# Causal relative-position attention followed by a routed expert layer

A Trainium2 kernel in raw Bass, and a series of changes to it. Each change is traced through the code, then its result is given.

The first block works through B batch items, and its loops, Pool's apart, take two per trip. The sync queue moves inputs and spills through DRAM, the tensor engine computes projections, scores, transposes and outputs, and the scalar and vector engines evacuate PSUM. Item n's attention runs beside the projections of item n + 1 and the normalisation, output projection and residual of item n - 1. The one PSUM bank `XB` serves all projections in turn, while buffers such as `xTb` and `qbd` alternate by `par`. A second block, `experts`, layer-normalises `R`, routes its tokens and adds the expert outputs back chunk by chunk. Counting semaphores order the queues against each other: each wait names a cumulative number of increments.

## The inputs

The reference program's inputs, by name, type and shape:

~~~text
L0_attn_x: float32 [16, 256, 128]
L0_attn_Wattn: float32 [128, 384]
L0_attn_battn: float32 [384]
L0_attn_Wproj: float32 [128, 128]
L0_attn_bproj: float32 [128]
L0_attn_embk: float32 [128, 8]
L0_attn_embv: float32 [128, 8]
L0_ffn_Wg_s: float32 [256, 128]
L0_ffn_Wu_s: float32 [256, 128]
L0_ffn_Wd_s: float32 [128, 256]
L0_ffn_Wg: float32 [8, 256, 128]
L0_ffn_Wu: float32 [8, 256, 128]
L0_ffn_Wd: float32 [8, 128, 256]
L0_ffn_Wr: float32 [8, 128]
L0_ffn_rb: float32 [8]
~~~

## The kernel

This version passes the check below. Parts that the changes do not touch are left out, as marked.

~~~python
from contextlib import ExitStack
import concourse.bass as bass
from concourse import mybir
ALU = mybir.AluOpType
ACT = mybir.ActivationFunctionType
AX = mybir.AxisListType
F32 = mybir.dt.float32
F16 = mybir.dt.float16
BF16 = mybir.dt.bfloat16
P = 128
EPS = 1e-5
def attention_and_experts(nc, x, xT, Wqkv, bq, bk, bv, Wp, bp, ekrev, evrev, Wup, Wdn, WrT, rb,
                          ident_in, m8_in, mh_in, sel8_in, causal_in, tri_in, out):
    B, T, C = x.shape
    H = 16
    D = C // H
    REL = T - P
    G = T // 8
    PAIRS = G // 2
    SCALE = 1.0 / float(D) ** 0.5
    E1 = Wup.shape[2]
    E = E1 - 1
    I = Wup.shape[3]
    TILES = B * T // P
    assert C == P and T == 2 * P and D == 8 and I == 2 * P and REL == P
    outer = ExitStack()
    with outer:
        def sem(name):
            return outer.enter_context(nc.semaphore(name))
        def keep(name, shape, dt):
            return outer.enter_context(nc.sbuf_tensor(name, shape, dt))
        R = keep("R", [P, TILES, C], F32)
        wup32 = keep("wup32", [P, 2, E1, I], F32)
        wdn32 = keep("wdn32", [P, E1, 2, C], F32)
        wr32 = keep("wr32", [P, E], F32)
        rb_bc = keep("rb_bc", [P, E], F32)
        ident = keep("ident", [P, P], F32)
        eps_col = keep("eps_col", [P, 1], F32)
        tri = keep("tri", [P, E, E], F32)
        moe_weights_in = sem("moe_weights_in")
        const_in = sem("const_in")
        att = ExitStack()
        with att:
            def sb(name, shape, dt):
                return att.enter_context(nc.sbuf_tensor(name, shape, dt))
# ... lines 46 to 50 left out
            bv_bc = sb("bv_bc", [P, C], F32)
            bp_bc = sb("bp_bc", [P, C], F32)
            m8 = sb("m8", [P, P], F16)
            mh = sb("mh", [P, P], F16)
            sel8 = sb("sel8", [P, P], BF16)
            causal = sb("causal", [P, 24], BF16)
            ESW = T + 8
            ek32 = sb("ek32", [P, ESW], F32)
            ekh = sb("ekh", [P, ESW], F16)
            ekl = sb("ekl", [P, ESW], F16)
            ev = sb("ev", [P, T, D], F32)
            evw = sb("evw", [P, 2, 16, 8, D], F32)
            xTb = [sb(f"xTb{i}", [P, T], F32) for i in range(2)]
            xb = sb("xb", [P, 2, C], F32)
            qs = sb("qs", [P, 2, T], F16)
            qbd = [sb(f"qbd{i}", [P, 2, G, P], F16) for i in range(2)]
            q2rep = sb("q2rep", [P, H, T], F16)
            q2 = [sb(f"q2_{i}", [P, G, P], F16) for i in range(2)]
            kf = sb("kf", [P, T], F32)
            khi = [sb(f"khi{i}", [P, T], F16) for i in range(2)]
            klo = [sb(f"klo{i}", [P, T], F16) for i in range(2)]
            v1 = [sb(f"v1_{i}", [P, 2, H, 32], F32) for i in range(2)]
            nmax = sb("nmax", [P, G], F32)
            WB = [P * (g // (G // 2) + 1) for g in range(G)]
            PB = [sum(WB[:g]) for g in range(G)]
# ... lines 76 to 78 left out
            z1 = sb("z1", [P, H // 4, T], F32)
            z2 = sb("z2", [P, H, 8, 16], F32)
            yT1 = sb("yT1", [P, T], F32)
            yT2 = sb("yT2", [P, T], F32)
            den = sb("den", [P, T], F32)
            ysum = sb("ysum", [P, T], F32)
            rden = sb("rden", [P, T], F32)
            yT = sb("yT", [P, T], F32)
            xpb = sb("xpb", [P, 2, C], F32)
            S = [att.enter_context(nc.psum_tensor(f"S{i}", [P, 512], F32)) for i in range(4)]
            TB = [att.enter_context(nc.psum_tensor(f"TB{i}", [P, 512], F32)) for i in range(3)]
            XB = att.enter_context(nc.psum_tensor("XB", [P, 512], F32))
            qd = [nc.dram_tensor(f"qd{i}", [2, H, D, T], F16, kind="Internal").ap() for i in range(2)]
            y1d = [nc.dram_tensor(f"y1d{i}", [H, D, T], F32, kind="Internal").ap() for i in range(2)]
            dnd = [nc.dram_tensor(f"dnd{i}", [H, D, T], F32, kind="Internal").ap() for i in range(2)]
            y2d = [nc.dram_tensor(f"y2d{i}", [H, D, T], F32, kind="Internal").ap() for i in range(2)]
            early_in = sem("early_in")
            zeroed = sem("zeroed")
            ek_ready = sem("ek_ready")
            bks_ready = sem("bks_ready")
            xT_in = [sem("xT_in0"), sem("xT_in1")]
            xb_in = sem("xb_in")
            qk_ready = sem("qk_ready")
            hi_done = sem("hi_done")
            qlo_done = sem("qlo_done")
            kf_done = sem("kf_done")
            klo_done = sem("klo_done")
            v_ready = sem("v_ready")
            v_done = sem("v_done")
            qbd_done = sem("qbd_done")
            evw_ready = sem("evw_ready")
# ... lines 110 to 120 left out
            y_out_v = sem("y_out_v")
            y_spill = sem("y_spill")
            y_back = sem("y_back")
            ysum_done = sem("ysum_done")
            rden_done = sem("rden_done")
            yT_done = sem("yT_done")
            xpb_done = sem("xpb_done")
            proj_ready = sem("proj_ready")
            r_done = sem("r_done")
            GROUPS = []
            for q in range(4):
                for blk in range(1 + q // 2):
                    GROUPS += [(8 * q, blk), (8 * q + 4, blk)]
            NG = len(GROUPS)
            OF_STRIP = [[k for k, (g, _) in enumerate(GROUPS) if g // 8 == q] for q in range(4)]
            Y_SPILLS = 8 + 16
            def pair_out_waits(eng, n):
                if not (isinstance(n, int) and n == 0):
                    eng.wait_ge(y_out_a, n * 3)
                    eng.wait_ge(y_out_v, n * 3)
            def group_out_wait(eng, n, k):
                if k >= 3:
                    if (k - 3) % 2 == 0:
                        eng.wait_ge(tr_out_a, n * 6 + (k - 3) // 2 + 1)
                    else:
                        eng.wait_ge(tr_out_v, n * 6 + (k - 3) // 2 + 1)
                elif not (isinstance(n, int) and n == 0):
                    kk = NG + k - 3
                    if kk % 2 == 0:
                        eng.wait_ge(tr_out_a, n * 6 - 6 + kk // 2 + 1)
                    else:
                        eng.wait_ge(tr_out_v, n * 6 - 6 + kk // 2 + 1)
            block = att.enter_context(nc.Block())
            @block.sync
            def _(sp):
                def load_xT(m, par):
                    sp.dma_start(xTb[par][:, :], xT[:, bass.ds(m * T, T)]).then_inc(xT_in[par], 16)
                def load_xb(n):
                    sp.dma_start(xb[:, :, :], x[bass.ds(n, 1), :, :].rearrange(
                        "o (i p) c -> p (o i) c", p=P)).then_inc(xb_in, 16)
                def spill_q(m, par):
                    sp.wait_ge(qlo_done, m + 1)
                    sp.dma_start(qd[par].rearrange("a h d t -> (h d) a t"), qs[:, :, :]).then_inc(q_spill, 16)
                def spread_q(m, par):
                    sp.wait_ge(q_spill, m * 16 + 16)
                    if not (isinstance(m, int) and m == 0):
                        sp.wait_ge(q2_done, m)
                    for a in range(2):
                        for t in range(8):
                            r = 64 * a + D * t
                            sp.dma_start(q2rep[r:r + D, :, :],
                                         qd[par][a].rearrange("h d t -> d h t")).then_inc(q2rep_in, 16)
                def spill_y(n, par):
                    sp.wait_ge(y_out_a, n * 3 + 3)
                    sp.wait_ge(y_out_v, n * 3 + 3)
                    for hq in range(4):
                        for dst, r in ((y1d, 0), (dnd, D)):
                            sp.dma_start(dst[par].rearrange("(j q) d t -> q d j t", q=4)[hq],
                                         z1[32 * hq + r:32 * hq + r + D, :, :]).then_inc(y_spill, 16)
                    for half in range(2):
                        for r in range(8):
                            row, tt = 64 * half + D * r, 7 - r
                            at = P * half + 16 * tt
                            sp.dma_start(y2d[par].rearrange("h d t -> d h t")[:, :, at:at + 16],
                                         z2[row:row + D, :, tt, :]).then_inc(y_spill, 16)
                def back_y(n, par):
                    sp.wait_ge(y_spill, (n + 1) * (16 * Y_SPILLS))
                    sp.wait_ge(yT_done, n + 1)
                    for dst, src in ((yT1, y1d), (den, dnd), (yT2, y2d)):
                        sp.dma_start(dst[:, :], src[par].rearrange("h d t -> (h d) t")).then_inc(y_back, 16)
                def step(n, par, first=False, last=False):
                    if not last:
                        if not first:
                            sp.wait_ge(v_ready, n)
                        load_xT(n + 1, 1 - par)
                    if not first:
                        sp.wait_ge(xpb_done, n)
                    load_xb(n)
                    if not first:
                        spill_y(n - 1, 1 - par)
                    if not last:
                        spill_q(n + 1, 1 - par)
                    if not first:
                        back_y(n - 1, 1 - par)
                    if not last:
                        spread_q(n + 1, 1 - par)
                load_xT(0, 0)
                sp.dma_start(wqkv[:, :], Wqkv).then_inc(early_in, 16)
                sp.dma_start(bq_col[:, :], bq).then_inc(early_in, 16)
                sp.dma_start(bk_col[:, :], bk).then_inc(early_in, 16)
                sp.dma_start(bv_bc[:, :], bv.partition_broadcast(P)).then_inc(early_in, 16)
                spill_q(0, 0)
                spread_q(0, 0)
                step(0, 0, first=True)
                with sp.Fori(0, B // 2 - 1, 1) as i:
                    step(i * 2 + 1, 1)
                    step(i * 2 + 2, 0)
                step(B - 1, 1, last=True)
                spill_y(B - 1, 1)
                back_y(B - 1, 1)
            @block.gpsimd
            def _(pool):
                for dst, src in ((m8, m8_in), (mh, mh_in), (sel8, sel8_in), (causal, causal_in), (ident, ident_in),
                                 (wp, Wp)):
                    pool.dma_start(dst[:, :], src).then_inc(const_in, 16)
                for a in range(2):
                    for t in range(8):
                        r = 64 * a + D * t
                        pool.dma_start(ek32[r:r + D, :], ekrev[:, 7 - t:7 - t + ESW]).then_inc(const_in, 16)
                pool.dma_start(ev[:, :, :].rearrange("p y d -> p (y d)"),
                               bass.AP(evrev.tensor, evrev.offset, [[D, P], [1, T * D]])).then_inc(const_in, 16)
                pool.dma_start(bp_bc[:, :], bp.partition_broadcast(P)).then_inc(const_in, 16)
                pool.dma_start(wup32[:, :, :, :], Wup).then_inc(moe_weights_in, 16)
                pool.dma_start(wdn32[:, :, :, :], Wdn).then_inc(moe_weights_in, 16)
                pool.dma_start(wr32[:, :], WrT).then_inc(moe_weights_in, 16)
                pool.dma_start(rb_bc[:, :], rb.partition_broadcast(P)).then_inc(moe_weights_in, 16)
                pool.dma_start(tri[:, :, :].rearrange("p a b -> p (a b)"), tri_in).then_inc(moe_weights_in, 16)
                nc.gpsimd.memset(prob[:, :], 0.0).then_inc(zeroed, 1)
                pool.wait_ge(const_in, CONSTS)
                def step(n):
                    pool.wait_ge(xb_in, n * 16 + 16)
                    pool.wait_ge(r_done, n + 1)
                    nc.gpsimd.tensor_tensor(xpb[:, :, :], xb[:, :, :], bp_bc[:, :].unsqueeze(1).broadcast_to([P, 2, C]),
                                            ALU.add).then_inc(xpb_done, 1)
                with pool.Fori(0, B, 1) as n:
                    step(n)
            @block.tensor
            def _(pe):
                def project_qk(m, par, halfm):
                    pe.wait_ge(xT_in[par], halfm * 16 + 16)
                    if not (isinstance(m, int) and m < 2):
                        pe.wait_ge(r_done, m - 1)
                    nc.tensor.matmul(XB[:, 0:T], wqkv[:, 0:C], xTb[par][:, :], start=True, stop=True)
                    nc.tensor.matmul(XB[:, T:2 * T], wqkv[:, C:2 * C], xTb[par][:, :], start=True,
                                     stop=True).then_inc(qk_ready, 1)
                def project_v(m, par):
                    pe.wait_ge(kf_done, m + 1)
                    nc.tensor.matmul(XB[:, 0:C], xTb[par][:, 0:P], wqkv[:, 2 * C:3 * C], start=True, stop=True)
                    nc.tensor.matmul(XB[:, C:2 * C], xTb[par][:, P:T], wqkv[:, 2 * C:3 * C], start=True,
                                     stop=True).then_inc(v_ready, 1)
                def project_out(n, m):
                    pe.wait_ge(yT_done, n + 2)
                    pe.wait_ge(v_done, m)
                    nc.tensor.matmul(XB[:, 0:C], yT[:, 0:P], wp[:, :], start=True, stop=True)
                    nc.tensor.matmul(XB[:, C:2 * C], yT[:, P:T], wp[:, :], start=True,
                                     stop=True).then_inc(proj_ready, 1)
                def scores(n, par, pairs):
                    for j in pairs:
                        bank = S[j % 4]
                        if j >= 4:
                            pe.wait_ge(exp_done, n * PAIRS + j - 3)
# ... lines 272 to 287 left out
                def turn(n, groups):
                    for k in groups:
                        g0, blk = GROUPS[k]
                        pe.wait_ge(exp_done, n * PAIRS + g0 // 2 + 2)
                        group_out_wait(pe, n, k)
                        for i in range(4):
                            at = PB[g0 + i] + P * blk
                            last = nc.tensor.transpose(TB[k % 3][:, P * i:P * i + P], prob[:, at:at + P],
                                                       ident[:, :])
                        last.then_inc(tr_ready, 1)
                def bank_free(n, k):
                    if k >= 4:
                        if k % 2 == 0:
                            pe.wait_ge(y_out_a, n * 3 + (k - 4) // 2 + 1)
                        else:
                            pe.wait_ge(y_out_v, n * 3 + (k - 4) // 2 + 1)
                def outputs(n, par):
# ... lines 305 to 323 left out
                    for k in range(2, 6):
# ... lines 325 to 333 left out
                        last.then_inc(y_ready, 1)
                def step(n, par, halfm, first=False, last=False):
                    pe.wait_ge(qbd_done, n * 2 + 2)
                    pe.wait_ge(klo_done, n + 1)
                    pe.wait_ge(q2_done, n + 1)
                    pe.wait_ge(v_done, n + 1)
                    if not last:
                        project_qk(n + 1, 1 - par, halfm)
                    pair_out_waits(pe, n)
                    scores(n, par, range(0, 4))
                    if not last:
                        project_v(n + 1, 1 - par)
                    scores(n, par, range(4, 8))
                    turn(n, OF_STRIP[0])
                    scores(n, par, range(8, 12))
                    turn(n, OF_STRIP[1])
                    scores(n, par, range(12, 14))
                    if not first:
                        project_out(n - 1, n + 1 if last else n + 2)
                    turn(n, OF_STRIP[2])
                    scores(n, par, range(14, 16))
                    turn(n, OF_STRIP[3])
                    outputs(n, par)
# ... lines 357 to 361 left out
                pe.wait_ge(evw_ready, 2)
                pe.wait_ge(zeroed, ZEROS)
                step(0, 0, 0, first=True)
                with pe.Fori(0, B // 2 - 1, 1) as i:
# ... lines 366 to 370 left out
            def _(act):
                def split_hi(m, par):
                    act.wait_ge(qk_ready, m + 1)
                    if not (isinstance(m, int) and m == 0):
                        act.wait_ge(qbd_done, m * 2)
                        act.wait_ge(q_spill, m * 16)
                    nc.scalar.activation(qs[:, 0, :], XB[:, 0:T], ACT.Identity, bias=bq_col[:, 0:1])
                    nc.scalar.activation(khi[par][:, :], XB[:, T:2 * T], ACT.Identity, bias=bks_col[:, 0:1],
                                         scale=SCALE).then_inc(hi_done, 1)
                def exps(n, pairs):
                    for j in pairs:
                        act.wait_ge(max_done, n * PAIRS + j + 1)
                        W2 = 16 * (j + 1)
                        for a in range(2):
                            g = 2 * j + a
                            last = nc.scalar.activation(prob[:, PB[g]:PB[g] + W2], S[j % 4][:, 256 * a:256 * a + W2],
                                                        ACT.Exp, bias=nmax[:, g:g + 1])
                        last.then_inc(exp_done, 1)
                def turned(n, groups):
                    for k in groups:
                        if k % 2 == 0:
                            g0, blk = GROUPS[k]
                            act.wait_ge(tr_ready, n * NG + k + 1)
                            dst = pt1[:, P * (g0 - G // 2):P * (g0 - G // 2) + 512] if blk else \
                                pt0[:, P * g0:P * g0 + 512]
                            nc.scalar.activation(dst, TB[k % 3][:, :], ACT.Copy).then_inc(tr_out_a, 1)
                def step(n, par, first=False, last=False):
                    if not last:
                        split_hi(n + 1, 1 - par)
                    exps(n, range(0, 8))
                    turned(n, OF_STRIP[0])
                    exps(n, range(8, 12))
                    turned(n, OF_STRIP[1])
                    exps(n, range(12, 14))
                    turned(n, OF_STRIP[2])
                    exps(n, range(14, 16))
                    turned(n, OF_STRIP[3])
                    if not first:
                        act.wait_ge(y_spill, n * (16 * Y_SPILLS))
                    act.wait_ge(y_ready, n * 6 + 1)
                    nc.scalar.activation(z1[:, 0:2, :], S[0][:, :], ACT.Copy).then_inc(y_out_a, 1)
                    for k in (2, 4):
                        act.wait_ge(y_ready, n * 6 + k + 1)
                        j0 = 4 * (k - 2)
                        nc.scalar.activation(z2[:, :, :, j0:j0 + 4].rearrange("p h t j -> p j t h"),
                                             S[k % 4][:, :].rearrange("p (j t h) -> p j t h", j=4, t=8),
                                             ACT.Copy).then_inc(y_out_a, 1)
                act.wait_ge(early_in, 64)
                act.wait_ge(bks_ready, 1)
                split_hi(0, 0)
                act.wait_ge(zeroed, ZEROS)
                step(0, 0, first=True)
                with act.Fori(0, B // 2 - 1, 1) as i:
                    step(i * 2 + 1, 1)
                    step(i * 2 + 2, 0)
                step(B - 1, 1, last=True)
            @block.vector
            def _(dve):
                def split_lo(m, par):
                    dve.wait_ge(hi_done, m + 1)
                    nc.vector.scalar_tensor_tensor(out=qs[:, 1, :], in0=XB[:, 0:T], scalar=bq_col[:, 0:1],
                                                   in1=qs[:, 0, :], op0=ALU.add, op1=ALU.subtract).then_inc(qlo_done, 1)
                    if not (isinstance(m, int) and m == 0):
                        dve.wait_ge(klo_done, m)
                    nc.vector.tensor_scalar(kf[:, :], XB[:, T:2 * T], bk_col[:, 0:1], SCALE, ALU.add,
                                            ALU.mult).then_inc(kf_done, 1)
                    dve.wait_ge(kf_done, m + 1)
                    nc.vector.tensor_tensor(klo[par][:, :], kf[:, :], khi[par][:, :],
                                            ALU.subtract).then_inc(klo_done, 1)
                def take_v(m, par):
                    dve.wait_ge(v_ready, m + 1)
                    nc.vector.tensor_tensor(v1[par][:, :, :, 0:D],
                                            XB[:, 0:2 * C].rearrange("p (b h d) -> p b h d", b=2, h=H),
                                            bv_bc[:, :].rearrange("p (h d) -> p h d", h=H).unsqueeze(1)
                                            .broadcast_to([P, 2, H, D]), ALU.add).then_inc(v_done, 1)
                def mask_q2(m, par):
                    dve.wait_ge(q2rep_in, (m + 1) * (16 * 16))
                    nc.vector.tensor_tensor(q2[par][:, :, :].rearrange("p g (h t) -> p g h t", h=H),
                                            q2rep[:, :, :].rearrange("p h (g t) -> p g h t", t=8),
                                            m8[:, :].rearrange("p (h t) -> p h t", h=H).unsqueeze(1)
                                            .broadcast_to([P, G, H, 8]), ALU.mult).then_inc(q2_done, 1)
                def mask_q(m, par):
                    dve.wait_ge(qlo_done, m + 1)
                    for a in range(2):
                        nc.vector.tensor_tensor(qbd[par][:, a, :, :].rearrange("p g (h t) -> p g h t", h=H),
                                                qs[:, a, :].rearrange("p (g t) -> p g t", t=8).unsqueeze(2)
                                                .broadcast_to([P, G, H, 8]),
                                                mh[:, :].rearrange("p (h t) -> p h t", h=H).unsqueeze(1)
                                                .broadcast_to([P, G, H, 8]), ALU.mult).then_inc(qbd_done, 1)
                def maxima(n, pairs):
                    for j in pairs:
                        W2 = 16 * (j + 1)
                        dve.wait_ge(score_ready, n * PAIRS + j + 1)
                        nc.vector.tensor_reduce(nmax[:, 2 * j:2 * j + 2],
                                                S[j % 4][:, :].rearrange("p (a w) -> p a w", a=2)[:, :, 0:W2],
                                                AX.X, ALU.max, negate=True).then_inc(max_done, 1)
                def turned(n, groups):
                    for k in groups:
                        if k % 2:
                            g0, blk = GROUPS[k]
                            dve.wait_ge(tr_ready, n * NG + k + 1)
                            dst = pt1[:, P * (g0 - G // 2):P * (g0 - G // 2) + 512] if blk else \
                                pt0[:, P * g0:P * g0 + 512]
                            nc.vector.tensor_copy(dst, TB[k % 3][:, :]).then_inc(tr_out_v, 1)
                def normalise(n):
                    dve.wait_ge(y_back, n * 48 + 48)
                    nc.vector.tensor_tensor(ysum[:, :], yT1[:, :], yT2[:, :], ALU.add).then_inc(ysum_done, 1)
                    nc.vector.reciprocal(rden[:, :], den[:, :]).then_inc(rden_done, 1)
                    dve.wait_ge(ysum_done, n + 1)
                    dve.wait_ge(rden_done, n + 1)
                    nc.vector.tensor_tensor(yT[:, :], ysum[:, :], rden[:, :], ALU.mult).then_inc(yT_done, 1)
                def residual(n):
                    dve.wait_ge(proj_ready, n + 1)
                    dve.wait_ge(xpb_done, n + 1)
                    nc.vector.tensor_tensor(R[:, bass.ds(n * 2, 2), :], XB[:, 0:2 * C].rearrange("p (i c) -> p i c", i=2),
                                            xpb[:, :, :], ALU.add).then_inc(r_done, 1)
                def step(n, par, first=False, last=False):
                    if not last:
                        split_lo(n + 1, 1 - par)
                    maxima(n, range(0, 4))
                    if not last:
                        take_v(n + 1, 1 - par)
                    maxima(n, range(4, 8))
                    turned(n, OF_STRIP[0])
                    if not last:
                        mask_q(n + 1, 1 - par)
                    maxima(n, range(8, 12))
                    if not first:
                        normalise(n - 1)
                    turned(n, OF_STRIP[1])
                    maxima(n, range(12, 14))
                    if not first:
                        residual(n - 1)
                    turned(n, OF_STRIP[2])
                    maxima(n, range(14, 16))
                    if not last:
                        mask_q2(n + 1, 1 - par)
                    turned(n, OF_STRIP[3])
                    if not first:
                        dve.wait_ge(y_spill, n * (16 * Y_SPILLS))
                    dve.wait_ge(y_ready, n * 6 + 2)
                    nc.vector.tensor_copy(z1[:, 2:4, :], S[1][:, :].rearrange("p (j t) -> p j t", j=2)).then_inc(y_out_v, 1)
                    for k in (3, 5):
                        dve.wait_ge(y_ready, n * 6 + k + 1)
                        j0 = 4 * (k - 2)
                        nc.vector.tensor_copy(z2[:, :, :, j0:j0 + 4].rearrange("p h t j -> p j t h"),
                                              S[k % 4][:, :].rearrange("p (j t h) -> p j t h", j=4, t=8)).then_inc(y_out_v, 1)
                for par in range(2):
                    nc.vector.memset(v1[par][:, :, :, D:32], 1.0).then_inc(zeroed, 1)
                nc.vector.memset(eps_col[:, :], EPS).then_inc(r_done, 1)
                nc.vector.memset(yT[:, :], 0.0).then_inc(yT_done, 1)
                nc.vector.memset(ekl[64:P, :], 0.0).then_inc(zeroed, 1)
                dve.wait_ge(early_in, 64)
                nc.vector.tensor_scalar(bks_col[:, :], bk_col[:, :], SCALE, None, ALU.mult).then_inc(bks_ready, 1)
                split_lo(0, 0)
                take_v(0, 0)
                dve.wait_ge(const_in, CONSTS)
                nc.vector.tensor_copy(ekh[:, :], ek32[:, :]).then_inc(ek_ready, 1)
                dve.wait_ge(ek_ready, 1)
                nc.vector.tensor_tensor(ekl[0:64, :], ek32[0:64, :], ekh[0:64, :], ALU.subtract).then_inc(ek_ready, 1)
# ... lines 531 to 534 left out
                mask_q2(0, 0)
                step(0, 0, first=True)
                with dve.Fori(0, B // 2 - 1, 1) as i:
                    step(i * 2 + 1, 1)
                    step(i * 2 + 2, 0)
                step(B - 1, 1, last=True)
                normalise(B - 1)
                residual(B - 1)
        experts(nc, sem, E, E1, I, TILES, R, wup32, wdn32, wr32, rb_bc, ident, eps_col, tri,
                moe_weights_in, out)
CONSTS = 16 * (6 + 16 + 2)
ZEROS = 1 + 3
def experts(nc, sem, E, E1, I, TILES, R, wup32, wdn32, wr32, rb_bc, ident, eps_col, tri,
            moe_weights_in, out):
    C = P
    CH = 4
    NCH = TILES // CH
    TOK = CH * P
    ctx = ExitStack()
    with ctx:
        def sb(name, shape, dt):
            return ctx.enter_context(nc.sbuf_tensor(name, shape, dt))
        def ps(name):
            return ctx.enter_context(nc.psum_tensor(name, [P, 512], F32))
        stats = sb("lnstats", [P, TILES, 6], F32)
        mv = sb("mv", [P, TILES, 2], F32)
        mv2 = sb("mv2", [P, TILES, 2], F32)
# ... lines 562 to 564 left out
        rstd2 = sb("rstd2", [P, TILES], F32)
        wuph = sb("wuph", [P, 2, E1, I], F16)
        wupl = sb("wupl", [P, 2, E1, I], F16)
        wrh = sb("wrh", [P, E], F16)
        wrl = sb("wrl", [P, E], F16)
# ... lines 570 to 576 left out
        rank = sb("rank", [P, TILES, E], F32)
        cw = sb("cw", [P, TILES, E1], F32)
        sg = [sb(f"sg{i}", [P, TOK], F32) for i in range(3)]
        hid = [sb(f"hid{i}", [P, TOK], F32) for i in range(6)]
        GB = [ps(f"GB{i}") for i in range(3)]
        UB = [ps(f"UB{i}") for i in range(3)]
        DB = [ps(f"DB{i}") for i in range(2)]
# ... lines 584 to 609 left out
        UNITS = 2 * E1
        block = ctx.enter_context(nc.Block())
        @block.sync
        def _(sp):
            o = out.rearrange("b (i p) c -> p (b i) c", p=P)
            for c in range(NCH):
                sp.wait_ge(fin_done, CH * (c + 1))
                sp.dma_start(o[:, CH * c:CH * c + CH, :], R[:, CH * c:CH * c + CH, :]).then_inc(stored, 16)
            sp.wait_ge(stored, 16 * NCH)
        @block.tensor
        def _(pe):
            for c in range(NCH):
                pe.wait_ge(ln_done, CH * (c + 1))
                if c >= 2:
                    pe.wait_ge(xt_out, c - 1)
                for i in range(CH):
                    last = nc.tensor.transpose(DB[c % 2][:, P * i:P * i + P], R[:, CH * c + i, :], ident[:, :])
                last.then_inc(xt_ready, 1)
            pe.wait_ge(w_split, 6)
            pe.wait_ge(xl_done, NCH)
            for t in range(TILES):
                o = GB[2][:, E * t:E * t + E]
                xh, xl = xTh[:, P * t:P * t + P], xTl[:, P * t:P * t + P]
                nc.tensor.matmul(o, xh, wrh[:, :], start=(t == 0), stop=False, skip_group_check=True)
                nc.tensor.matmul(o, xh, wrl[:, :], start=False, stop=False, skip_group_check=True)
                last = nc.tensor.matmul(o, xl, wrh[:, :], start=False, stop=True, skip_group_check=True)
            last.then_inc(logit_ready, 1)
            pe.wait_ge(xt_out, NCH)
            def up(c, e, k):
                u = 2 * e + k
                if u >= 3 or not isinstance(c, int) or c > 0:
                    pe.wait_ge(hid_done, c * UNITS + u - 2)
                if u == 2:
                    pe.wait_ge(logit_done, 1)
                for w, bank in ((0, GB[u % 3]), (1, UB[u % 3])):
                    wh = wuph[:, w, e, P * k:P * k + P]
                    wl = wupl[:, w, e, P * k:P * k + P]
                    nc.tensor.matmul(bank[:, :], wh, xTh[:, bass.ds(c * TOK, TOK)], start=True, stop=False)
                    nc.tensor.matmul(bank[:, :], wh, xTl[:, bass.ds(c * TOK, TOK)], start=False, stop=False)
                    last = nc.tensor.matmul(bank[:, :], wl, xTh[:, bass.ds(c * TOK, TOK)], start=False, stop=True)
                last.then_inc(up_ready, 1)
            def down(c, e, par):
                pe.wait_ge(hid_done, c * UNITS + 2 * e + 2)
                if not (isinstance(c, int) and c == 0 and e < 2):
                    pe.wait_ge(acc_done, (c * E1 + e - 1) * CH)
                for i in range(CH):
                    for k in range(2):
                        u = 2 * e + k
                        last = nc.tensor.matmul(DB[(e + par) % 2][:, P * i:P * i + P], hid[u % 6][:, P * i:P * i + P],
                                                wdn32[:, e, k, :], start=(k == 0), stop=(k == 1))
                last.then_inc(down_ready, 1)
            def chunk(c, par):
                for e in range(E1):
                    up(c, e, 0)
                    up(c, e, 1)
                    if e:
                        down(c, e - 1, par)
                down(c, E1 - 1, par)
            chunk(0, 0)
            chunk(1, 1)
            with pe.Fori(1, NCH // 2, 1) as i:
                chunk(i * 2, 0)
                chunk(i * 2 + 1, 1)
        @block.scalar
        def _(act):
            act.wait_ge(mv_done, TILES)
            nc.scalar.activation(std[:, :], mv[:, :, 1], ACT.Sqrt, bias=eps_col[:, 0:1]).then_inc(std_done, 1)
            for c in range(NCH):
                act.wait_ge(xt_ready, c + 1)
                nc.scalar.activation(xT32[:, TOK * c:TOK * c + TOK], DB[c % 2][:, :], ACT.Copy).then_inc(xt_out, 1)
            act.wait_ge(logit_done, 1)
            nc.scalar.activation(pr[:, :, :], logit[:, :, :], ACT.Sigmoid).then_inc(pr_done, 1)
            def chunk(c):
                for u in range(UNITS):
                    act.wait_ge(up_ready, c * UNITS + u + 1)
                    if u >= 3 or not isinstance(c, int) or c > 0:
                        act.wait_ge(hid_done, c * UNITS + u - 2)
                    nc.scalar.activation(sg[u % 3][:, :], GB[u % 3][:, :], ACT.Silu).then_inc(silu_done, 1)
            chunk(0)
            with act.Fori(1, NCH, 1) as c:
                chunk(c)
            act.wait_ge(mv2_done, TILES)
            nc.scalar.activation(std2[:, :], mv2[:, :, 1], ACT.Sqrt, bias=eps_col[:, 0:1]).then_inc(std2_done, 1)
        @block.vector
        def _(dve):
            for t in range(TILES):
                nc.vector.bn_stats(stats[:, t, :], R[:, t, :]).then_inc(st1, 1)
            for t in range(TILES):
                dve.wait_ge(st1, t + 1)
                nc.vector.bn_aggr(mv[:, t, :], stats[:, t, :]).then_inc(mv_done, 1)
            dve.wait_ge(moe_weights_in, 16 * 5)
            nc.vector.tensor_copy(wuph[:, 0, :, :], wup32[:, 0, :, :]).then_inc(w_split, 1)
# ... lines 702 to 721 left out
            nc.vector.tensor_tensor(logit[:, :, :], GB[2][:, 0:TILES * E].rearrange("p (t e) -> p t e", e=E),
                                    rb_bc[:, :].unsqueeze(1).broadcast_to([P, TILES, E]), ALU.add).then_inc(logit_done, 1)
            dve.wait_ge(pr_done, 1)
            mine = pr[:, :, :].unsqueeze(3).broadcast_to([P, TILES, E, E])
            other = pr[:, :, :].unsqueeze(2).broadcast_to([P, TILES, E, E])
            nc.vector.tensor_tensor(gt[:, :, :, :], other, mine, ALU.is_gt).then_inc(rank_steps, 1)
            nc.vector.tensor_tensor(eq[:, :, :, :], other, mine, ALU.is_equal).then_inc(rank_steps, 1)
            dve.wait_ge(rank_steps, 3)
            nc.vector.tensor_tensor(eq[:, :, :, :], eq[:, :, :, :], tri[:, :, :].unsqueeze(1).broadcast_to([P, TILES, E, E]),
                                    ALU.mult).then_inc(rank_steps, 1)
            dve.wait_ge(rank_steps, 4)
            nc.vector.tensor_tensor(gt[:, :, :, :], gt[:, :, :, :], eq[:, :, :, :], ALU.add).then_inc(rank_steps, 1)
            dve.wait_ge(rank_steps, 5)
            nc.vector.tensor_reduce(rank[:, :, :], gt[:, :, :, :], AX.X, ALU.add).then_inc(rank_steps, 1)
            dve.wait_ge(rank_steps, 6)
            nc.vector.scalar_tensor_tensor(out=cw[:, :, 1:E1], in0=rank[:, :, :], scalar=1.5, in1=pr[:, :, :],
                                           op0=ALU.is_lt, op1=ALU.mult).then_inc(cw_done, 1)
            dve.wait_ge(cw_done, 1)
            def hidden(c, u):
                dve.wait_ge(silu_done, c * UNITS + u + 1)
                if u >= 6 or not isinstance(c, int) or c > 0:
                    dve.wait_ge(down_ready, c * E1 + (u - 6) // 2 + 1)
                nc.vector.tensor_tensor(hid[u % 6][:, :], sg[u % 3][:, :], UB[u % 3][:, :], ALU.mult).then_inc(hid_done, 1)
            def add(c, e, par):
                dve.wait_ge(down_ready, c * E1 + e + 1)
                if not (isinstance(c, int) and c == 0 and e == 0):
                    dve.wait_ge(acc_done, (c * E1 + e) * CH)
                for i in range(CH):
                    t = c * CH + i
                    nc.vector.scalar_tensor_tensor(out=R[:, bass.ds(t, 1), :], in0=DB[(e + par) % 2][:, P * i:P * i + P].unsqueeze(1),
                                                   scalar=cw[:, bass.ds(t, 1), e],
                                                   in1=R[:, bass.ds(t, 1), :], op0=ALU.mult, op1=ALU.add).then_inc(acc_done, 1)
            def chunk(c, par):
                for e in range(E1):
                    hidden(c, 2 * e)
                    hidden(c, 2 * e + 1)
                    if e:
                        add(c, e - 1, par)
                add(c, E1 - 1, par)
                dve.wait_ge(acc_done, (c * E1 + E1) * CH)
                for i in range(CH):
                    t = c * CH + i
                    nc.vector.bn_stats(stats[:, bass.ds(t, 1), :].rearrange("p o s -> p (o s)"), R[:, bass.ds(t, 1), :].rearrange("p o c -> p (o c)")).then_inc(st2, 1)
            chunk(0, 0)
            chunk(1, 1)
            with dve.Fori(1, NCH // 2, 1) as i:
                chunk(i * 2, 0)
                chunk(i * 2 + 1, 1)
            dve.wait_ge(st2, TILES)
            for t in range(TILES):
                nc.vector.bn_aggr(mv2[:, t, :], stats[:, t, :]).then_inc(mv2_done, 1)
            dve.wait_ge(std2_done, 1)
            nc.vector.reciprocal(rstd2[:, :], std2[:, :]).then_inc(rstd2_done, 1)
# ... lines 775 to 778 left out
def kernel(L0_attn_x, L0_attn_Wattn, L0_attn_battn, L0_attn_Wproj, L0_attn_bproj, L0_attn_embk,
# ... lines 780 to 787 left out
    B, T, C = x.shape
    E = L0_ffn_Wr.shape[0]
# ... lines 790 to 814 left out
    args = [nc.dram_tensor(f"in_{k}", a.shape, mybir.dt.from_np(a.dtype), kind="ExternalInput").ap()
            for k, a in arrays.items()]
    out = nc.dram_tensor("out_0", x.shape, F32, kind="ExternalOutput").ap()
# ... lines 818 to 821 left out
~~~

## The check

Each version is built for the chip and then run in the instruction-level simulator with its race detector on. The run must end, and the outputs must be finite and agree with the reference within bounds. A version can fail by a data race (a PSUM bank conflict among them), a semaphore race, a deadlock, NaN or inf, wrong values, a read of memory that it has not written, or a refusal by the build. The simulator fills memory that was never written with NaN and refuses most reads of bytes that still belong to an earlier tile.

## Change 1, to the kernel above

~~~diff
--- before.py
+++ after.py
@@ -185,7 +185,8 @@
                                          z2[row:row + D, :, tt, :]).then_inc(y_spill, 16)
                 def back_y(n, par):
                     sp.wait_ge(y_spill, (n + 1) * (16 * Y_SPILLS))
-                    sp.wait_ge(yT_done, n + 1)
+                    if not (isinstance(n, int) and n == 0):
+                        sp.wait_ge(yT_done, n)
                     for dst, src in ((yT1, y1d), (den, dnd), (yT2, y2d)):
                         sp.dma_start(dst[:, :], src[par].rearrange("h d t -> (h d) t")).then_inc(y_back, 16)
                 def step(n, par, first=False, last=False):
~~~

`back_y(n)` now waits for `yT_done` at `n` instead of `n + 1`, and skips that wait when `n` is the Python integer 0. Two things are to be checked: whether `normalise(n - 1)` has finished reading `yT1`, `den` and `yT2` before `back_y(n)` refills them, and whether the lowered threshold fits a `yT_done` count that starts with the memset of `yT`.

In `normalise(n - 1)` the add of `yT1` and `yT2` raises `ysum_done` to n, and the reciprocal of `den` raises `rden_done` to n. The vector queue waits for both values before its multiply into `yT`. The Trainium skill's page "PSUM — Partial Sum Buffer" states that an increment attached to an engine instruction fires on completion, so past those waits the three reads are over.

The vector `step(n)` calls `normalise(n - 1)` before its three output copies, which take `y_out_v` to 3n + 3. `spill_y(n)` waits for that value, and its 24 transfers take `y_spill` to (n + 1) * 384, which `back_y(n)` awaits first. The refill follows the reads through this chain, without `yT_done`.

The memset makes `yT_done` 1 and `normalise(j)` makes it j + 2, so threshold n names `normalise(n - 2)`, or the memset for n = 1. Either precedes `normalise(n - 1)` on the vector queue, so the value is reachable. In the loop's first trip the argument is `i * 2` = 0, and a wait for 0 passes. `project_out(n)` keeps n + 2, which is `normalise(n)`.

Verdict: it passes the check.

Result: the version passed the check.

## Change 2, on top of change 1

~~~diff
--- before.py
+++ after.py
@@ -30,6 +30,7 @@
         def keep(name, shape, dt):
             return outer.enter_context(nc.sbuf_tensor(name, shape, dt))
         R = keep("R", [P, TILES, C], F32)
+        stats = keep("stats", [P, TILES, 6], F32)
         wup32 = keep("wup32", [P, 2, E1, I], F32)
         wdn32 = keep("wdn32", [P, E1, 2, C], F32)
         wr32 = keep("wr32", [P, E], F32)
@@ -61,7 +62,7 @@
             ev = sb("ev", [P, T, D], F32)
             evw = sb("evw", [P, 2, 16, 8, D], F32)
             xTb = [sb(f"xTb{i}", [P, T], F32) for i in range(2)]
-            xb = sb("xb", [P, 2, C], F32)
+            xb = [sb(f"xb{i}", [P, 2, C], F32) for i in range(2)]
             qs = sb("qs", [P, 2, T], F16)
             qbd = [sb(f"qbd{i}", [P, 2, G, P], F16) for i in range(2)]
             q2rep = sb("q2rep", [P, H, T], F16)
@@ -85,6 +86,7 @@
             rden = sb("rden", [P, T], F32)
             yT = sb("yT", [P, T], F32)
             xpb = sb("xpb", [P, 2, C], F32)
+            rtile = sb("rtile", [P, 2, C], F32)
             S = [att.enter_context(nc.psum_tensor(f"S{i}", [P, 512], F32)) for i in range(4)]
             TB = [att.enter_context(nc.psum_tensor(f"TB{i}", [P, 512], F32)) for i in range(3)]
             XB = att.enter_context(nc.psum_tensor("XB", [P, 512], F32))
@@ -97,7 +99,7 @@
             ek_ready = sem("ek_ready")
             bks_ready = sem("bks_ready")
             xT_in = [sem("xT_in0"), sem("xT_in1")]
-            xb_in = sem("xb_in")
+            xb_in = [sem("xb_in0"), sem("xb_in1")]
             qk_ready = sem("qk_ready")
             hi_done = sem("hi_done")
             qlo_done = sem("qlo_done")
@@ -127,6 +129,8 @@
             xpb_done = sem("xpb_done")
             proj_ready = sem("proj_ready")
             r_done = sem("r_done")
+            r_copied = sem("r_copied")
+            stats_done = sem("stats_done")
             GROUPS = []
             for q in range(4):
                 for blk in range(1 + q // 2):
@@ -155,9 +159,9 @@
             def _(sp):
                 def load_xT(m, par):
                     sp.dma_start(xTb[par][:, :], xT[:, bass.ds(m * T, T)]).then_inc(xT_in[par], 16)
-                def load_xb(n):
-                    sp.dma_start(xb[:, :, :], x[bass.ds(n, 1), :, :].rearrange(
-                        "o (i p) c -> p (o i) c", p=P)).then_inc(xb_in, 16)
+                def load_xb(n, par):
+                    sp.dma_start(xb[par][:, :, :], x[bass.ds(n, 1), :, :].rearrange(
+                        "o (i p) c -> p (o i) c", p=P)).then_inc(xb_in[par], 16)
                 def spill_q(m, par):
                     sp.wait_ge(qlo_done, m + 1)
                     sp.dma_start(qd[par].rearrange("a h d t -> (h d) a t"), qs[:, :, :]).then_inc(q_spill, 16)
@@ -194,9 +198,9 @@
                         if not first:
                             sp.wait_ge(v_ready, n)
                         load_xT(n + 1, 1 - par)
-                    if not first:
-                        sp.wait_ge(xpb_done, n)
-                    load_xb(n)
+                    if not (first or (isinstance(n, int) and n == 1)):
+                        sp.wait_ge(xpb_done, n - 1)
+                    load_xb(n, par)
                     if not first:
                         spill_y(n - 1, 1 - par)
                     if not last:
@@ -238,19 +242,23 @@
                 pool.dma_start(tri[:, :, :].rearrange("p a b -> p (a b)"), tri_in).then_inc(moe_weights_in, 16)
                 nc.gpsimd.memset(prob[:, :], 0.0).then_inc(zeroed, 1)
                 pool.wait_ge(const_in, CONSTS)
-                def step(n):
-                    pool.wait_ge(xb_in, n * 16 + 16)
-                    pool.wait_ge(r_done, n + 1)
-                    nc.gpsimd.tensor_tensor(xpb[:, :, :], xb[:, :, :], bp_bc[:, :].unsqueeze(1).broadcast_to([P, 2, C]),
+                def step(n, par, halfn):
+                    pool.wait_ge(xb_in[par], halfn * 16 + 16)
+                    if not (isinstance(n, int) and n == 0):
+                        pool.wait_ge(r_done, n)
+                    nc.gpsimd.tensor_tensor(xpb[:, :, :], xb[par][:, :, :], bp_bc[:, :].unsqueeze(1).broadcast_to([P, 2, C]),
                                             ALU.add).then_inc(xpb_done, 1)
-                with pool.Fori(0, B, 1) as n:
-                    step(n)
+                step(0, 0, 0)
+                with pool.Fori(0, B // 2 - 1, 1) as i:
+                    step(i * 2 + 1, 1, i)
+                    step(i * 2 + 2, 0, i + 1)
+                step(B - 1, 1, B // 2 - 1)
             @block.tensor
             def _(pe):
                 def project_qk(m, par, halfm):
                     pe.wait_ge(xT_in[par], halfm * 16 + 16)
-                    if not (isinstance(m, int) and m < 2):
-                        pe.wait_ge(r_done, m - 1)
+                    if not (isinstance(m, int) and m < 3):
+                        pe.wait_ge(r_done, m - 2)
                     nc.tensor.matmul(XB[:, 0:T], wqkv[:, 0:C], xTb[par][:, :], start=True, stop=True)
                     nc.tensor.matmul(XB[:, T:2 * T], wqkv[:, C:2 * C], xTb[par][:, :], start=True,
                                      stop=True).then_inc(qk_ready, 1)
@@ -260,7 +268,7 @@
                     nc.tensor.matmul(XB[:, C:2 * C], xTb[par][:, P:T], wqkv[:, 2 * C:3 * C], start=True,
                                      stop=True).then_inc(v_ready, 1)
                 def project_out(n, m):
-                    pe.wait_ge(yT_done, n + 2)
+                    pe.wait_ge(yT_done, n + 1)
                     pe.wait_ge(v_done, m)
                     nc.tensor.matmul(XB[:, 0:C], yT[:, 0:P], wp[:, :], start=True, stop=True)
                     nc.tensor.matmul(XB[:, C:2 * C], yT[:, P:T], wp[:, :], start=True,
@@ -518,8 +526,7 @@
                                               S[k % 4][:, :].rearrange("p (j t h) -> p j t h", j=4, t=8)).then_inc(y_out_v, 1)
                 for par in range(2):
                     nc.vector.memset(v1[par][:, :, :, D:32], 1.0).then_inc(zeroed, 1)
-                nc.vector.memset(eps_col[:, :], EPS).then_inc(r_done, 1)
-                nc.vector.memset(yT[:, :], 0.0).then_inc(yT_done, 1)
+                nc.vector.memset(eps_col[:, :], EPS).then_inc(zeroed, 1)
                 nc.vector.memset(ekl[64:P, :], 0.0).then_inc(zeroed, 1)
                 dve.wait_ge(early_in, 64)
                 nc.vector.tensor_scalar(bks_col[:, :], bk_col[:, :], SCALE, None, ALU.mult).then_inc(bks_ready, 1)
@@ -544,7 +551,7 @@
         experts(nc, sem, E, E1, I, TILES, R, wup32, wdn32, wr32, rb_bc, ident, eps_col, tri,
                 moe_weights_in, out)
 CONSTS = 16 * (6 + 16 + 2)
-ZEROS = 1 + 3
+ZEROS = 1 + 4
 def experts(nc, sem, E, E1, I, TILES, R, wup32, wdn32, wr32, rb_bc, ident, eps_col, tri,
             moe_weights_in, out):
     C = P
~~~

The change double-buffers `xb` and `xb_in`, drops the initial increments of `r_done` and `yT_done`, shifts waits to match, counts the `eps_col` memset in `zeroed`, and adds unused tensors and semaphores. Two things are to be checked: whether every wait on `r_done` and `yT_done` names the intended event in counts starting at 0, and whether each load into `xb[par]` follows the last read of that buffer.

With both memset increments gone, `residual(n)` raises `r_done` to n + 1 and `normalise(n)` raises `yT_done` to n + 1. Pool's add n overwrites `xpb` after `r_done` reaches n, so `residual(n - 1)` has read it. From n = 2, `project_qk(n + 1)` waits for `m - 2` = n - 1, which is `residual(n - 2)`, the last reader of `XB`; before that the last reader is `take_v(n)`, covered by the tensor step's wait for `v_done` at n + 1. `project_out(n)` waits for n + 1, its own `normalise(n)`. `back_y(n)` waits for n, now `normalise(n - 1)`, which precedes the output copies that `spill_y(n)` has awaited. In `zeroed`, `prob`, two `v1`, `eps_col` and `ekl` make 5, equal to `ZEROS`.

Load n fills `xb[par]`, last read by Pool's add n - 2, and that add raises `xpb_done` to n - 1, the value awaited. Loads 0 and 1 have no earlier reader; in the loop, n = 1 waits for 0.

In the other direction, loads 2h and 2h + 1 each take their own `xb_in` to 16h + 16. Pool waits for `halfn * 16 + 16` with `halfn` equal to h, so every add meets its own load.

Verdict: it passes the check.

Result: the version passed the check.

## Change 3, on top of change 2

~~~diff
--- before.py
+++ after.py
@@ -199,7 +199,7 @@
                             sp.wait_ge(v_ready, n)
                         load_xT(n + 1, 1 - par)
                     if not (first or (isinstance(n, int) and n == 1)):
-                        sp.wait_ge(xpb_done, n - 1)
+                        sp.wait_ge(r_done, n - 1)
                     load_xb(n, par)
                     if not first:
                         spill_y(n - 1, 1 - par)
@@ -647,6 +647,8 @@
                 u = 2 * e + k
                 if u >= 3 or not isinstance(c, int) or c > 0:
                     pe.wait_ge(hid_done, c * UNITS + u - 2)
+                if not (isinstance(c, int)) or c > 0 or u >= 2:
+                    pass
                 if u == 2:
                     pe.wait_ge(logit_done, 1)
                 for w, bank in ((0, GB[u % 3]), (1, UB[u % 3])):
@@ -747,7 +749,9 @@
             dve.wait_ge(cw_done, 1)
             def hidden(c, u):
                 dve.wait_ge(silu_done, c * UNITS + u + 1)
-                if u >= 6 or not isinstance(c, int) or c > 0:
+                if u >= 6:
+                    dve.wait_ge(down_ready, c * E1 + (u - 6) // 2 + 1)
+                elif not isinstance(c, int) or c > 0:
                     dve.wait_ge(down_ready, c * E1 + (u - 6) // 2 + 1)
                 nc.vector.tensor_tensor(hid[u % 6][:, :], sg[u % 3][:, :], UB[u % 3][:, :], ALU.mult).then_inc(hid_done, 1)
             def add(c, e, par):
~~~

`load_xb` is now preceded by a wait on `r_done` instead of `xpb_done`, `up` gains an `if` holding only `pass`, and the condition in `hidden` becomes two branches. Two things are to be checked: whether `r_done` at `n - 1` is reachable there and implies that `xb[par]` has been read, and whether `hidden` waits for the same `down_ready` value for every `c` and `u`.

`residual(n - 2)` waits for `xpb_done` at n - 1, which Pool's add n - 2 gives once it has read `xb[par]`, the buffer of the same parity. Its own write then raises `r_done` to n - 1. That value therefore implies that the buffer has been read.

`residual(n - 2)` stands in the vector `step(n - 1)`. It needs `project_out(n - 2)`, hence `normalise(n - 2)`, hence `back_y(n - 2)`, which the sync queue issued in its own `step(n - 1)`. Nothing there needs load n, and `load_xT(n + 1, 1 - par)` is issued ahead of the wait. The next sync call, `spill_y(n - 1, 1 - par)`, already needs `y_out_v` at 3n, which comes after this residual in the same vector step. In the loop, n = 1 waits for 0.

Both branches in `hidden` hold the same wait, `c * E1 + (u - 6) // 2 + 1`, and together they cover the old condition. Only integer c = 0 with u from 0 to 5 goes without, where the six `hid` buffers are first written. The `pass` in `up` emits nothing, and for a loop variable its test stops at `isinstance`.

Verdict: it passes the check.

Result: the version passed the check.
